# A change to a kernel

A Trainium2 kernel in Tile. Each change is traced through the code before it is run; then its result is given, and at the end why.

## The kernel

This version passes the check below. Parts that the changes do not touch are left out, as marked.

~~~python
from contextlib import ExitStack
import concourse.bass as bass
import concourse.tile as tile
from concourse import mybir
from concourse.masks import make_identity
from concourse._compat import with_exitstack
F32 = mybir.dt.float32
I32 = mybir.dt.int32
AF = mybir.ActivationFunctionType
ALU = mybir.AluOpType
AX = mybir.AxisListType
PSUM = bass.MemoryType.PSUM
def merge(*lists):
    order = [
        ((i + 0.5) / len(steps), n, i) for n, steps in enumerate(lists) for i in range(len(steps))
    ]
    for _, n, i in sorted(order):
        lists[n][i]()
@with_exitstack
def kernel_body(
    ctx: ExitStack,
    tc: tile.TileContext,
# ... lines 23 to 39 left out
):
    nc = tc.nc
    B, N, D = x.shape
    C, M = ctxT.shape[1], ctxT.shape[2]
    H, HD = 16, 16
    E, _, F = gate_w.shape
    KD = D // 128
    CW = C - 128
    NG = H // 4
    R_MAX, R_MASK = HD, HD + 1
    KC = 125
    NKC = M // KC
    NF = F // 128
    T = B * N
    TOP = 2
    BLK = 128
    CAP = T
    NBLK = TOP * T // BLK + E - 1
    BMAX = CAP // BLK
    FIRST = B - 5
    NA = -(-(TOP * FIRST * N - E * (BLK - 1)) // BLK)
    NB = NBLK - NA
    MAIN = NB - 3
    WB = 2 * F + D
    EPS = 1e-5
    BIG = 1e30
    PE, SP = mybir.EngineType.PE, mybir.EngineType.SP
    DVE, ACT = mybir.EngineType.DVE, mybir.EngineType.Activation
    POOL = mybir.EngineType.Pool
    const = ctx.enter_context(tc.tile_pool(name="const", bufs=1))
    small = ctx.enter_context(tc.tile_pool(name="small", bufs=2))
    wpool = ctx.enter_context(tc.tile_pool(name="w", bufs=1))
    dram = ctx.enter_context(tc.tile_pool(name="dram", bufs=1, space=bass.MemoryType.DRAM))
    normed = dram.tile([T, D], F32, name="normed", tag="normed")
    routed = dram.tile([E * CAP, 2], F32, name="routed", tag="routed")
    out_rows = out.rearrange("b n d -> (b n) d")
    bias_d = dram.tile([E, WB], F32, name="bias_d", tag="bias_d")
    wg = wpool.tile([128, E, KD, F], F32, name="wg", tag="wg")
    wu = wpool.tile([128, E, KD, F], F32, name="wu", tag="wu")
    wd = wpool.tile([128, E, NF, D], F32, name="wd", tag="wd")
    def load_w(e):
        return [
            lambda: nc.scalar.dma_start(
                out=wg[:, e], in_=gate_w[e].rearrange("(k p) f -> p k f", p=128)
            ),
            lambda: nc.scalar.dma_start(
                out=wu[:, e], in_=up_w[e].rearrange("(k p) f -> p k f", p=128)
            ),
            lambda: nc.scalar.dma_start(
                out=wd[:, e], in_=down_w[e].rearrange("(k p) d -> p k d", p=128)
            ),
        ]
    ident = const.tile([128, 128], F32)
    make_identity(nc, ident)
    mhalf = const.tile([128, 1], F32)
    nc.gpsimd.memset(mhalf, -0.5)
    tiny = const.tile([128, 1], F32)
    nc.gpsimd.memset(tiny, 1e-9)
    rwT = const.tile([128, KD, E], F32)
    ones = const.tile([128, 128], F32)
    nc.gpsimd.memset(ones, 1.0)
    ahead = const.tile([N, N], F32)
# ... lines 102 to 105 left out
    region = const.tile([128, E], F32)
    for e in range(E):
        nc.gpsimd.memset(region[:, e : e + 1], float(e * CAP))
    number_i = const.tile([N, B], I32)
    nc.gpsimd.iota(number_i, pattern=[[N, B]], base=0, channel_multiplier=1)
    number = const.tile([N, B], F32)
    nc.gpsimd.tensor_copy(number, number_i)
    lane_i = const.tile([128, 1], I32)
    nc.gpsimd.iota(lane_i, pattern=[[0, 1]], base=0, channel_multiplier=1)
    lane = const.tile([128, 1], F32)
    nc.gpsimd.tensor_copy(lane, lane_i)
    index_i = const.tile([128, NBLK], I32)
    nc.gpsimd.iota(index_i, pattern=[[1, NBLK]], base=0, channel_multiplier=0)
    index = const.tile([128, NBLK], F32)
    nc.gpsimd.tensor_copy(index, index_i)
    upto = const.tile([128, E, E], F32)
# ... lines 122 to 125 left out
    clear = const.tile([128, D], F32)
    nc.gpsimd.memset(clear, 0.0)
    counts = [const.tile([N, E], F32, name=f"counts{i}") for i in range(2)]
    nc.gpsimd.memset(counts[0], 0.0)
    with tc.tile_pool(name="lconst", bufs=1) as lc, tc.tile_pool(
        name="l2", bufs=2
    ) as l2, tc.tile_pool(name="pt", bufs=3) as ptp, tc.tile_pool(
        name="ps_s", bufs=2, space=PSUM
    ) as ps_s, tc.tile_pool(name="ps_m", bufs=3, space=PSUM) as ps_m, tc.tile_pool(
        name="ps_o", bufs=1, space=PSUM
    ) as ps_o, tc.manual_schedule(engines={PE, SP, DVE, ACT}), ExitStack() as room:
        ac = room.enter_context(tc.tile_pool(name="aconst", bufs=1))
        a2 = room.enter_context(tc.tile_pool(name="a2", bufs=2))
        early = ExitStack()
        early.enter_context(tc.manual_schedule(engines={POOL}))
        ctx_tiles, xas, xss = {}, {}, {}
        def load_wide(tile, rows, part, q=nc.sync):
            if part == 0:
                q.dma_start(out=tile[:, 0, :], in_=rows[:128])
            else:
                for i in range(2):
                    q.dma_start(out=tile[i * CW : (i + 1) * CW, 1, :], in_=rows[128:])
        def load_ctx(b, q=nc.sync):
            ctx_tiles[b] = a2.tile([128, 2, M], F32, name=f"c_{b}", tag="c", bufs=3)
            for part in range(2 if b else 0):
                load_wide(ctx_tiles[b], ctxT[b], part, q)
        def load_xa(b, q=nc.sync):
            xas[b] = a2.tile([N, D], F32, name=f"xa_{b}", tag="xa", bufs=3)
            q.dma_start(out=xas[b], in_=x[b])
        def load_xs(b):
            xss[b] = l2.tile([N, D], F32, name=f"xs_{b}", tag="xs", bufs=3)
            nc.sync.dma_start(out=xss[b], in_=x[b])
        mu = ac.tile([B, M], mybir.dt.uint8)
# ... lines 159 to 161 left out
        wk_sb = ac.tile([128, 2, D], F32)
# ... lines 163 to 166 left out
        wq_sb = ac.tile([128, KD, D], F32)
        nc.scalar.dma_start(out=wq_sb, in_=wq.rearrange("(k p) d -> p k d", p=128))
        load_wide(wk_sb, wk, 1, nc.scalar)
        table = ac.tile([128, 1], F32)
# ... lines 171 to 173 left out
        wv_sb = ac.tile([128, 2, D], F32)
        for part in range(2):
            load_wide(wv_sb, wv, part, nc.scalar)
        gates = const.tile([128, 2], F32)
        wo_sb = lc.tile([128, KD, D], F32)
        stage_b = ac.tile([128, 2, E * NF], F32, name="stage_b")
        def load_more():
            nc.sync.dma_start(out=gates[:, 0:1], in_=g_xattn.partition_broadcast(128))
            nc.sync.dma_start(out=gates[:, 1:2], in_=g_ffn.partition_broadcast(128))
            nc.sync.dma_start(out=wo_sb, in_=wo.rearrange("(k p) d -> p k d", p=128))
            nc.sync.dma_start(out=rwT, in_=routerT.rearrange("(k p) e -> p k e", p=128))
            nc.sync.dma_start(out=stage_b[:, 0, :], in_=gate_bT)
            nc.sync.dma_start(out=stage_b[:, 1, :], in_=up_bT)
            nc.sync.dma_start(out=bias_d[:, 2 * F :], in_=down_b)
            nc.sync.dma_start(
                out=routed.rearrange("(p r) w -> p (r w)", p=128),
                in_=clear[:, : E * CAP * 2 // 128],
            )
        id4 = ident.rearrange("p (r d) -> p r d", d=32)
        row_max = ac.tile([128, 1], F32)
        nc.vector.reduce_sum(row_max, id4[:, :, R_MAX], axis=AX.X)
        k_sb = [
            (lc if i == (B - 1) % 3 else ac).tile([128, NG, M], F32, name=f"k{i}")
            for i in range(3)
        ]
        v_sb = [
            (lc if i == (B - 1) % 2 else ac).tile([KC, NKC, H // 2, 3, HD], F32, name=f"v{i}")
            for i in range(2)
        ]
        q_sb = [ac.tile([128, NG, 2 * N], F32, name=f"q{i}") for i in range(2)]
        mt = ac.tile([N, NG, 4, 32], F32)
        def set_keys(i, copy):
            copy(
                k_sb[i].rearrange("p g m -> p (g m)"), row_max.to_broadcast([128, NG * M])
            )
        def set_queries(i):
            nc.gpsimd.tensor_copy(
                q_sb[i].rearrange("p g n -> p (g n)"), row_mask.to_broadcast([128, NG * 2 * N])
            )
        set_keys(0, nc.vector.tensor_copy)
        row_mask = ac.tile([128, 1], F32)
        nc.vector.reduce_sum(row_mask, id4[:, :, R_MASK], axis=AX.X)
        wqp = [ptp.tile([128, H, 32], F32, name=f"wqp{k}", tag="pt") for k in range(KD)]
        for k in range(KD):
            nc.gpsimd.memset(wqp[k], 0.0)
        scrap = lc.tile([1, 1], F32)
        iota_e = lc.tile([N, E], F32)
        valid = ac.tile([B, 1], F32)
        nc.vector.reduce_max(valid, mu, axis=AX.X)
        valid_b = ac.tile([B, 128], F32)
        nc.vector.tensor_copy(valid_b, valid.to_broadcast([B, 128]))
        low = ac.tile([B, 1], F32)
        nc.vector.tensor_scalar(low, valid, BIG, None, ALU.mult)
        warm = ps_m.tile([128, 512], F32, name="warm", tag="m")
        for _ in range(8):
            nc.tensor.matmul(warm[:, :128], lhsT=ident, rhs=ident, start=True, stop=True)
        vps = ps_m.tile([128, 512], F32, name="vps", tag="m")
        nc.tensor.transpose(vps[:, :B], valid_b, ident[:B, :B])
        q_scale = ac.tile([128, B], F32)
        mb = ac.tile([B, M], F32)
        tg = const.tile([128, 2], F32)
        def bias_rows():
            for i in range(2):
                bps = ps_m.tile([128, 512], F32, name=f"bps{i}", tag="m")
                nc.tensor.transpose(bps[: E * NF, :128], stage_b[:, i, :], ident)
                bsb = small.tile([E * NF, 128], F32, name=f"bsb{i}", tag=f"bsb{i}", bufs=1)
                nc.scalar.copy(bsb, bps[: E * NF, :128])
                nc.sync.dma_start(
                    out=bias_d[:, i * F : (i + 1) * F].rearrange("e (k p) -> e k p", p=128),
                    in_=bsb,
                )
        st = [{} for _ in range(B)]
        pairs = [{} for _ in range(B // 2)]
        def apart(ins, b, what):
            if b >= FIRST:
                tc.declare_no_dep(ins.ins, group=what + "_first", reason="rows of others")
                tc.add_to_no_dep_group(what + "_late", ins.ins)
        def first(ins, j, what):
            if j < NA:
                tc.declare_no_dep(ins.ins, group=what + "_late", reason="rows of others")
                tc.add_to_no_dep_group(what + "_first", ins.ins)
        def ln_stats(s, src):
            stats = small.tile([N, nc.vector.BN_STATS_DIM], F32, name="stats", tag="stats")
            nc.vector.bn_stats(stats, src)
            s["mv"] = small.tile([N, nc.vector.BN_AGGR_DIM], F32, name="mv", tag="mv", bufs=4)
            nc.vector.bn_aggr(s["mv"], stats)
            ve = small.tile([N, 1], F32, name="ve", tag="ve")
            nc.vector.tensor_scalar_add(ve, s["mv"][:, 1:2], EPS)
            s["rstd"] = small.tile([N, 1], F32, name="rstd", tag="rstd", bufs=4)
            nc.gpsimd.tensor_tensor(s["rstd"], ve, mhalf[:N], ALU.pow)
        def ln_apply(s, src, dst):
            nc.vector.tensor_scalar(
                dst, src, s["mv"][:, 0:1], s["rstd"], ALU.subtract, ALU.mult
            )
        def norm_a(b):
            ln_stats(st[b], xas[b])
        def norm_b(b):
            st[b]["xn"] = a2.tile([N, D], F32, name=f"xn_{b}", tag="xn")
            ln_apply(st[b], xas[b], st[b]["xn"])
        def turn_x(b):
            pr = pairs[b // 2]
            if b % 2 == 0:
                pr["xnT"] = a2.tile([128, KD, 2, N], F32, name=f"xnT_{b}", tag="xnT")
            ps = ps_m.tile([128, 512], F32, name=f"xt_{b}", tag="m")
# ... lines 278 to 289 left out
        def queries(b):
            pr, u = pairs[b // 2], b % 2
            ps = ps_m.tile([128, 512], F32, name=f"q_{b}", tag="m")
# ... lines 293 to 300 left out
            if u == 0:
                pr["qc"] = a2.tile([128, 2, 2 * N], F32, name=f"qc_{b}", tag="qc", bufs=1)
            nc.vector.tensor_copy(pr["qc"][:, u], ps[:, : 2 * N])
        def first_queries(u):
            q1 = pairs[0]["q1"] = q_sb[0]
            ps = ps_m.tile([128, 512], F32, name=f"fq_{u}", tag="m")
# ... lines 307 to 323 left out
        def spread_queries(b):
            if b % 2 == 0:
                return
            qc = pairs[b // 2]["qc"]
            q1 = pairs[b // 2]["q1"] = q_sb[b // 2 % 2]
            for r in range(4):
                for gh in range(2):
                    nc.sync.dma_start(
                        out=q1[32 * r : 32 * r + HD, gh : NG : 2, :],
                        in_=qc[64 * gh + 16 * r : 64 * gh + 16 * r + HD],
                    )
        def masks(b):
            for r in range(4):
                row = 32 * r + R_MASK
                nc.sync.dma_start(
                    out=k_sb[b % 3][row : row + 1],
                    in_=mb[b : b + 1].unsqueeze(1).to_broadcast([1, NG, M]),
                )
        def keys(b, j):
            c = ctx_tiles[b]
            if j == 0:
                st[b]["kc"] = a2.tile([128, 2, M], F32, name=f"kc_{b}", tag="kc", bufs=2)
            ps = st[b]["kp", j] = ps_m.tile([128, 512], F32, name=f"kp_{b}_{j}", tag="m")
            nc.tensor.matmul(
                ps[:, :M], lhsT=wk_sb[:, 0, j * 128 : (j + 1) * 128], rhs=c[:, 0, :],
                start=True, stop=False,
            )
        def keys_end(b):
            c = ctx_tiles[b]
            for j in range(2):
                rows = slice(j * CW, (j + 1) * CW)
                nc.tensor.matmul(
                    st[b]["kp", j][:, :M],
                    lhsT=wk_sb[rows, 1, j * 128 : (j + 1) * 128],
                    rhs=c[rows, 1, :],
                    start=False, stop=True,
                )
            for j in range(2):
                keys_out(b, j)
        def keys_out(b, j):
            ps = st[b]["kp", j]
            nc.scalar.copy(st[b]["kc"][:, j, :], ps[:, :M])
            if j == 1:
                spread_keys(b, 0)
                if b > 0:
                    spread_keys(b, 1)
        def spread_keys(b, gh, q=nc.sync):
            kt, kc = k_sb[b % 3], st[b]["kc"]
            for r in range(4):
                q.dma_start(
                    out=kt[32 * r : 32 * r + HD, gh : NG : 2, :],
                    in_=kc[64 * gh + 16 * r : 64 * gh + 16 * r + HD],
                )
        def values(b, chunks):
            ct = ctx_tiles[b]
            pss = []
            for c in chunks:
                ps = ps_m.tile([128, 512], F32, name=f"vp_{b}_{c}", tag="m")
# ... lines 382 to 385 left out
                )
            for i, (c, ps) in enumerate(zip(chunks, pss)):
                rows = slice(i * CW, (i + 1) * CW)
                nc.tensor.matmul(
# ... lines 390 to 399 left out
        def maxima(b, u):
            g, rp = divmod(u, 2)
            q1, kt = pairs[b // 2]["q1"], k_sb[b % 3]
            ps = ps_s.tile([128, 2, 512], F32, name=f"s_{b}_{u}", tag="s")
            def head(j):
                rows = slice(32 * (2 * rp + j), 32 * (2 * rp + j) + 32)
                nc.tensor.matmul(
                    ps[:N, j, :M],
                    lhsT=q1[rows, g, (b % 2) * N : (b % 2 + 1) * N],
                    rhs=kt[rows, g, :],
                    start=True,
                    stop=True,
                )
            def empty():
                nc.vector.reduce_max(
                    mt[:, g, 2 * rp : 2 * rp + 2, R_MAX], ps[:N, :, :M], axis=AX.X
                )
            return [lambda j=j: head(j) for j in range(2)], empty
        def q_less_max(b):
            ps = ps_m.tile([128, 512], F32, name=f"mt_{b}", tag="m")
# ... lines 420 to 425 left out
            st[b]["q2"] = l2.tile([128, NG, N], F32, name=f"q2_{b}", tag="q2")
# ... lines 427 to 432 left out
        def scores(b, u):
            c, rp = divmod(u, 2)
            q2, kt = st[b]["q2"], k_sb[b % 3]
            ps = ps_s.tile([128, 2, 512], F32, name=f"st_{b}_{u}", tag="s")
            def group(g):
                for j in range(2):
                    rows = slice(32 * (2 * rp + j), 32 * (2 * rp + j) + 32)
                    nc.tensor.matmul(
                        ps[:KC, j, g * N : (g + 1) * N],
                        lhsT=kt[rows, g, c * KC : (c + 1) * KC],
                        rhs=q2[rows, g, :],
                        start=True,
                        stop=True,
                    )
            def empty():
                pt = st[b][u] = ptp.tile([KC, 2, NG * N], F32, name=f"pt_{b}_{u}", tag="pt")
                nc.scalar.activation(pt, ps[:KC, :, : NG * N], AF.Exp)
            return [lambda g=g: group(g) for g in range(NG)], empty
        def both(i, first, second):
            units = [
                what(i + shift, u) for what, shift, u in (first, second) if 0 <= i + shift < B
            ]
            merge(*(steps for steps, _ in units))
            for _, empty in units:
                empty()
        def weighted(b, c):
            if c == 0:
                st[b]["o"] = ps_o.tile([128, 512], F32, name=f"o_{b}", tag="o")
# ... lines 461 to 472 left out
            if c == NKC - 1:
                st[b]["osb"] = l2.tile([128, NG * N], F32, name=f"osb_{b}", tag="osb", bufs=1)
                nc.scalar.copy(st[b]["osb"], o[:, : NG * N])
        def turn_o(b):
            s = st[b]
            ps = ps_m.tile([128, 512], F32, name=f"ot_{b}", tag="m")
# ... lines 479 to 483 left out
            rd = small.tile([N, H // 2, 2], F32, name="rd", tag="rd")
            nc.vector.reciprocal(rd, o4[:, :, 1:3, 0])
            s["on"] = l2.tile([N, H // 2, 2, HD], F32, name=f"on_{b}", tag="on", bufs=1)
# ... lines 487 to 492 left out
        def turn_on(b):
            s = st[b]
            ps = ps_m.tile([128, 512], F32, name=f"ont_{b}", tag="m")
            on = s["on"].rearrange("p h t d -> p (h t d)")
            for k in range(KD):
                nc.tensor.transpose(
                    ps[:, k * N : (k + 1) * N], on[:, k * 128 : (k + 1) * 128], ident[:N, :N]
                )
            s["onT"] = l2.tile([128, KD * N], F32, name=f"onT_{b}", tag="onT", bufs=1)
            nc.scalar.copy(s["onT"], ps[:, : KD * N])
        def project(b):
            s, xb = st[b], xss[b]
            ps = ps_m.tile([128, 512], F32, name=f"pr_{b}", tag="m")
# ... lines 506 to 518 left out
        def norm2(b):
            s = st[b]
            s["row"] = l2.tile([N, D], F32, name=f"row_{b}", tag="row")
            ln_apply(s, xss[b], s["row"])
            nc.sync.dma_start(out=normed[b * N : (b + 1) * N], in_=s["row"])
            s["ent"] = small.tile([N, TOP, 2], F32, name=f"ent_{b}", tag="ent", bufs=3)
            nc.gpsimd.tensor_copy(
                s["ent"][:, :, 0], number[:, b : b + 1].to_broadcast([N, TOP])
            )
        def turn_x2(b):
            s = st[b]
            ps = ps_m.tile([128, 512], F32, name=f"x2t_{b}", tag="m")
            for k in range(KD):
                nc.tensor.transpose(
                    ps[:, k * N : (k + 1) * N],
                    s["row"][:, k * 128 : (k + 1) * 128],
                    ident[:N, :N],
                )
            s["x2"] = l2.tile([128, KD * N], F32, name=f"x2_{b}", tag="x2", bufs=1)
            nc.scalar.copy(s["x2"], ps[:, : KD * N])
        def logits(b):
            s = st[b]
            lp = ps_m.tile([128, 512], F32, name=f"lg_{b}", tag="m")
# ... lines 542 to 546 left out
            mx = small.tile([N, 1], F32, name="mx", tag="mx")
            nc.vector.reduce_max(mx, lp[:N, :E], axis=AX.X)
            ex = small.tile([N, E], F32, name="ex", tag="ex")
            nc.vector.tensor_scalar(ex, lp[:N, :E], mx, None, ALU.subtract)
            s["exp_in"] = ex
        def logits_exp(b):
            s = st[b]
            s["ex"] = small.tile([N, E], F32, name="exx", tag="exx")
            nc.scalar.activation(s["ex"], s["exp_in"], AF.Exp)
        def choose(b):
            s = st[b]
            sm = small.tile([N, 1], F32, name="sm", tag="sm")
            nc.vector.reduce_sum(sm, s["ex"], axis=AX.X)
            nc.vector.reciprocal(sm, sm)
            pr = small.tile([N, E], F32, name="pr", tag="pr")
            nc.vector.tensor_scalar(pr, s["ex"], sm, None, ALU.mult)
            top = small.tile([N, 8], F32, name="top", tag="top")
            nc.vector.max(top, pr)
            which = small.tile([N, 8], mybir.dt.uint32, name="which", tag="which")
            nc.vector.max_index(which, top, pr)
            tot = small.tile([N, 1], F32, name="tot", tag="tot")
# ... lines 568 to 574 left out
            own = small.tile([N, TOP], F32, name="own", tag="own")
            nc.vector.tensor_copy(own, which[:, 0:TOP])
            s["ch"] = small.tile([N, TOP, E], F32, name="ch", tag="ch")
# ... lines 578 to 583 left out
            s["sel"] = small.tile([N, E], F32, name="sel", tag="sel")
            nc.vector.tensor_tensor(s["sel"], s["ch"][:, 0], s["ch"][:, 1], ALU.add)
        def place(b):
            s = st[b]
            pos = ps_m.tile([128, 512], F32, name=f"pos_{b}", tag="m")
# ... lines 589 to 593 left out
            at = small.tile([N, E], F32, name="at", tag="at")
            nc.vector.tensor_tensor(at, pos[:N, :E], region[:N], ALU.add)
            both = small.tile([N, TOP, E], F32, name="both", tag="both")
# ... lines 597 to 599 left out
            picked = small.tile([N, TOP], F32, name="picked", tag="picked")
            nc.vector.reduce_sum(picked, both, axis=AX.X)
            slot = small.tile([N, TOP], I32, name="slot", tag="slot")
# ... lines 603 to 633 left out
        def tm(t, m):
            return both, (scores, -1, t), (maxima, 0, m)
# ... lines 636 to 700 left out
        def row_counts():
            ps = ps_m.tile([128, 512], F32, name="cps", tag="m")
            nc.tensor.matmul(
                ps[:, :E], lhsT=ones[:N, :], rhs=counts[plan["n"] % 2], start=True, stop=True
            )
            return ps[:, :E]
        def sums_of(rows, factor, out, name):
            sums = lc.tile([128, E, E], F32, name=name)
            nc.vector.scalar_tensor_tensor(
                sums, upto, factor, rows.unsqueeze(1).to_broadcast([128, E, E]),
                ALU.mult, ALU.mult,
            )
            nc.vector.reduce_sum(out, sums, axis=AX.X)
        def whole_blocks(nb, count, most, name):
            more = lc.tile([128, E, most], F32, name=name)
            full = [128, E, most]
            nc.vector.scalar_tensor_tensor(
                more,
                index[:, 1 : most + 1].unsqueeze(1).to_broadcast(full),
                float(BLK),
                count.unsqueeze(2).to_broadcast(full),
                ALU.mult,
                ALU.is_le,
            )
            nc.vector.reduce_sum(nb, more, axis=AX.X)
        first_a = lc.tile([128, NA], I32)
        expert_a = lc.tile([128, NA], I32)
        base_a = lc.tile([128, E], F32)
        taken = lc.tile([128, E], F32)
        behind = lc.tile([128, E], F32)
        nb_a = lc.tile([128, E], F32)
        end_a = lc.tile([128, E], F32)
        begin_a = lc.tile([128, E], F32)
        past_a = lc.tile([128, NA, E], F32)
        own_a = lc.tile([128, NA, E], F32)
        at_a = lc.tile([128, NA], F32)
# ... lines 737 to 739 left out
            def rows():
                plan["n"] = FIRST
                pa["count"] = row_counts()
# ... lines 743 to 772 left out
        def plan_taken():
            nc.vector.tensor_scalar(behind, begin_a, float(NA), None, ALU.min)
            nc.vector.scalar_tensor_tensor(
                taken, end_a, float(NA), behind, ALU.min, ALU.subtract
            )
            nc.vector.scalar_tensor_tensor(
                behind, taken, float(BLK), region, ALU.mult, ALU.add
            )
        bs = [{} for _ in range(NBLK)]
        ents = lc.tile([BLK, NBLK, 2], F32, name="ents")
        toks = lc.tile([BLK, NBLK], I32, name="toks")
        LEAD = 4
        columns = {"a": (first_a, expert_a)}
        def of_block(j):
            return ("a", j) if j < NA else ("b", j - NA)
        def load_list(j):
            which, n = of_block(j)
            at = nc.values_load(
                columns[which][0][0:1, n : n + 1],
                engines=[SP], min_val=0, max_val=E * CAP - BLK,
            )
            first(
                nc.sync.dma_start(out=ents[:, j, :], in_=routed[bass.ds(at, BLK), :]), j, "lists"
            )
        def tokens(j, n):
            nc.vector.tensor_copy(toks[:, j : j + n], ents[:, j : j + n, 0])
        def gather(j):
            bs[j]["x"] = ptp.tile([BLK, D], F32, name=f"x_{j}", tag="x", bufs=LEAD + 1)
            nc.gpsimd.indirect_dma_start(
                out=bs[j]["x"],
                out_offset=None,
                in_=normed[: FIRST * N] if j < NA else normed,
                in_offset=bass.IndirectOffsetOnAxis(toks[:, j : j + 1], 0),
            )
# ... lines 807 to 839 left out
        rp = room.enter_context(tc.tile_pool(name="rows", bufs=3))
        hp = room.enter_context(tc.tile_pool(name="h", bufs=2))
        room.enter_context(tc.manual_schedule(engines={POOL}))
        def load_bias(j):
            which, n = of_block(j)
            ex = nc.values_load(
                columns[which][1][0:1, n : n + 1], engines=[SP], min_val=0, max_val=E - 1
            )
            bs[j]["b"] = rp.tile([BLK, WB], F32, name=f"b_{j}", tag="b", bufs=4)
            nc.sync.dma_start(
                out=bs[j]["b"],
                in_=bias_d[bass.ds(ex, 1)].partition_broadcast(BLK).rearrange("p o w -> p (o w)"),
            )
        FULL, LAST = NA + E, NA + MAIN
        pp = room.enter_context(tc.tile_pool(name="plan", bufs=1))
        E2 = 2 * E
        def column(name, n=1, d=None, dtype=F32):
            return pp.tile([128, n] if d is None else [128, n, d], dtype, name=name)
# ... lines 858 to 869 left out
        tos = pp.tile([BLK, E], I32, name="tos")
        row_i, row_n = column("row_i", BLK, dtype=I32), column("row_n", BLK)
        nc.gpsimd.iota(row_i, pattern=[[1, BLK]], base=0, channel_multiplier=0)
        V = nc.vector
        def by_column(t):
            return t.unsqueeze(1).to_broadcast([128, NB, E2])
        def by_part(t):
            return t.unsqueeze(2).to_broadcast([128, NB, E2])
        def plan_lanes():
            V.tensor_copy(row_n, row_i)
            V.tensor_scalar(sizes[:, E:], region, 0.0, float(BLK), ALU.mult, ALU.add)
        def plan_rest():
            def rows():
                plan["n"] = B
                V.tensor_copy(count, row_counts())
            def experts():
                parts = [128, NB, 2, E]
                V.tensor_tensor(
                    work.rearrange("p n (h e) -> p n h e", e=E),
                    own.rearrange("p n (h e) -> p n h e", e=E),
                    index[:, :E].unsqueeze(1).unsqueeze(1).to_broadcast(parts),
                    ALU.mult,
                )
            return [
                rows,
                lambda: whole_blocks(whole_n, count, BMAX, "more_b"),
                lambda: V.tensor_tensor(sized[:, E:], whole_n, taken, ALU.subtract),
                lambda: V.scalar_tensor_tensor(
                    rest, whole_n, -float(BLK), count, ALU.mult, ALU.add
                ),
                lambda: V.tensor_scalar(sized[:, :E], rest, 0.0, None, ALU.is_gt),
                lambda: sums_of(sized[:, :E], 1.0, ends[:, :E], "sums_r"),
                lambda: sums_of(sized[:, E:], 1.0, ends[:, E:], "sums_w"),
                lambda: V.tensor_scalar(
                    ends[:, E:], ends[:, E:], ends[:, E - 1 : E], None, ALU.add
                ),
                lambda: V.tensor_tensor(begins, ends, sized, ALU.subtract),
                lambda: V.tensor_scalar(over, ends[:, E2 - 1 :], -float(MAIN), None, ALU.add),
                lambda: V.tensor_tensor(own, by_column(begins), by_part(where), ALU.is_le),
                lambda: V.tensor_tensor(work, by_column(ends), by_part(where), ALU.is_le),
                lambda: V.tensor_tensor(own, own, work, ALU.subtract),
                lambda: V.scalar_tensor_tensor(
                    bases[:, :E], whole_n, float(BLK), region, ALU.mult, ALU.add
                ),
                lambda: V.tensor_copy(bases[:, E:], behind),
                lambda: V.scalar_tensor_tensor(
                    bases, begins, -float(BLK), bases, ALU.mult, ALU.add
                ),
                lambda: V.scalar_tensor_tensor(
                    work, by_part(where), float(BLK), by_column(bases), ALU.mult, ALU.add
                ),
                lambda: V.tensor_tensor(work, work, own, ALU.mult),
                lambda: V.reduce_sum(at, work, axis=AX.X),
                lambda: V.tensor_copy(first_b, at),
                experts,
                lambda: V.reduce_sum(expert, work, axis=AX.X),
                lambda: V.tensor_copy(expert_b, expert),
                lambda: V.tensor_tensor(work, own, by_column(sizes), ALU.mult),
                lambda: V.reduce_sum(left, work, axis=AX.X),
                lambda: V.tensor_scalar(here, left, lane, None, ALU.is_gt),
                lambda: V.tensor_scalar(over_i, over, 0.0, None, ALU.max),
            ]
        pending = []
        def targets(j, n):
            m = slice(j - NA, j - NA + n)
            V.tensor_tensor(ents[:, j : j + n, 1], ents[:, j : j + n, 1], here[:, m], ALU.mult)
            if j < FULL:
                u = hp.tile([BLK, 2], F32, name=f"u_{j}", tag="u")
                V.scalar_tensor_tensor(
                    u, ents[:, j : j + n, 0], lane, left[:, m], ALU.subtract, ALU.add
                )
                behind_it = [
                    hp.tile([BLK, BLK], F32, name=f"bi_{j}_{i}", tag="bi", bufs=4)
                    for i in range(n)
                ]
                for i, t in enumerate(behind_it):
                    V.tensor_scalar(t, row_n, u[:, i : i + 1], None, ALU.is_ge)
                pending.append((j, n, behind_it))
        def aim():
            for j, n, behind_it in pending:
                m = slice(j - NA, j - NA + n)
                ps = ps_o.tile([128, 512], F32, name=f"ai_{j}", tag="o")
                for i, t in enumerate(behind_it):
                    nc.tensor.matmul(
                        ps[:, i * E : (i + 1) * E], lhsT=t, rhs=here[:, :E], start=True, stop=True
                    )
                other = hp.tile([BLK, 2], F32, name=f"ot_{j}", tag="ot")
                for i in range(n):
                    k = j - NA + i
                    V.scalar_tensor_tensor(
                        other[:, i : i + 1], ps[:, i * E + k : i * E + k + 1], lane, left[:, k : k + 1],
                        ALU.add, ALU.subtract,
                    )
                own_t = hp.tile([BLK, 2], F32, name=f"ow_{j}", tag="ow")
                V.tensor_tensor(own_t, ents[:, j : j + n, 0], other, ALU.subtract)
                V.tensor_tensor(own_t, own_t, here[:, m], ALU.mult)
                V.tensor_tensor(tos[:, m], own_t, other, ALU.add)
            pending.clear()
        def turn(j):
            s = bs[j]
            ps = ps_m.tile([128, 512], F32, name=f"bx_{j}", tag="m")
            for k in range(KD):
                nc.tensor.transpose(
                    ps[:, k * BLK : (k + 1) * BLK], s["x"][:, k * 128 : (k + 1) * 128], ident
                )
            s["xT"] = rp.tile([128, KD, BLK], F32, name=f"xT_{j}", tag="xT")
            nc.scalar.copy(s["xT"].rearrange("p k n -> p (k n)"), ps[:, : KD * BLK])
        def gate(j):
            s = bs[j]
            which, n = of_block(j)
            s["e"] = nc.values_load(
                columns[which][1][0:1, n : n + 1], engines=[PE], min_val=0, max_val=E - 1
            )
            s["ps"] = ps_s.tile([128, 2, 512], F32, name=f"gu_{j}", tag="s")
            product(j, 0, wg)
        def product(j, i, w):
            s = bs[j]
            for k in range(KD):
                nc.tensor.matmul(
                    s["ps"][:, i, :F],
                    lhsT=s["xT"][:, k, :],
                    rhs=w[:, bass.ds(s["e"], 1), k, :].rearrange("p o f -> p (o f)"),
                    start=(k == 0),
                    stop=(k == KD - 1),
                )
        def up(j):
            product(j, 1, wu)
            gated(j)
            upped(j)
        def with_bias(j, i):
            s = bs[j]
            nc.vector.tensor_tensor(
                s["gu"][:, i], s["ps"][:, i, :F], s["b"][:, i * F : (i + 1) * F], ALU.add
            )
        def gated(j):
            s = bs[j]
            s["gu"] = hp.tile([BLK, 2, F], F32, name=f"gu_{j}", tag="gu")
            with_bias(j, 0)
            s["sg"] = hp.tile([BLK, F], F32, name=f"sg_{j}", tag="sg")
            nc.scalar.activation(s["sg"], s["gu"][:, 0], AF.Tanh, scale=0.5)
        def upped(j):
            s = bs[j]
            with_bias(j, 1)
            gu, sg = s["gu"], s["sg"]
            nc.vector.scalar_tensor_tensor(sg, sg, 1.0, gu[:, 0], ALU.add, ALU.mult)
            s["h"] = hp.tile([BLK, F], F32, name=f"h_{j}", tag="h")
            nc.vector.tensor_tensor(s["h"], sg, gu[:, 1], ALU.mult)
            s["pb"] = hp.tile([BLK, D], F32, name=f"pb_{j}", tag="pb", bufs=3)
            nc.scalar.activation(
                s["pb"], s["b"][:, 2 * F :], AF.Copy, scale=ents[:, j, 1:2]
            )
        def turn_h(j):
            s = bs[j]
            ps = ps_m.tile([128, 512], F32, name=f"ht_{j}", tag="m")
            for f in range(NF):
                nc.tensor.transpose(
                    ps[:, f * BLK : (f + 1) * BLK], s["h"][:, f * 128 : (f + 1) * 128], ident
                )
            s["hT"] = hp.tile([128, NF, BLK], F32, name=f"hT_{j}", tag="hT")
            nc.scalar.activation(
                s["hT"].rearrange("p k n -> p (k n)"), ps[:, : NF * BLK], AF.Copy, scale=0.5
            )
        def down(j):
            s = bs[j]
            pd = ps_m.tile([128, 512], F32, name=f"pd_{j}", tag="m")
            for f in range(NF):
                nc.tensor.matmul(
                    pd[:, :D],
                    lhsT=s["hT"][:, f, :],
                    rhs=wd[:, bass.ds(s["e"], 1), f, :].rearrange("p o d -> p (o d)"),
                    start=(f == 0),
                    stop=(f == NF - 1),
                )
            y = hp.tile([BLK, D], F32, name=f"y_{j}", tag="y", bufs=6)
            nc.vector.scalar_tensor_tensor(
                y, pd[:, :D], ents[:, j, 1:2], s["pb"], ALU.mult, ALU.add
            )
            dest = out_rows[: FIRST * N] if j < NA else out_rows
            to = tos[:, j - NA : j - NA + 1] if NA <= j < FULL else toks[:, j : j + 1]
            nc.gpsimd.indirect_dma_start(
                out=dest,
                out_offset=bass.IndirectOffsetOnAxis(to, 0),
                in_=y,
                in_offset=None,
                compute_op=ALU.add,
            )
        listed = [0]
        def others(j):
            aim()
            if 0 <= j + 4 < LAST:
                load_bias(j + 4)
            for _ in range(2):
                if 0 < listed[0] < min(LAST, j + LEAD + 6):
                    load_list(listed[0])
                    listed[0] += 1
            ahead_j = j + LEAD
            if NA + 4 <= ahead_j < LAST and (ahead_j - NA) % 2 == 0:
                tokens(ahead_j, min(2, LAST - ahead_j))
                targets(ahead_j, min(2, LAST - ahead_j))
            if LEAD <= ahead_j < NA or NA + 4 <= ahead_j < LAST:
                gather(ahead_j)
            if j > 0:
                down(j - 1)
        pieces = [lambda: turn(0)]
        for j in range(LAST - 1):
            def begin(j=j):
                gate(j)
                turn(j + 1)
                if j > 0:
                    turn_h(j - 1)
            pieces += [begin, lambda j=j: up(j), lambda j=j: others(j)]
        def ending():
            j = LAST - 1
            gate(j)
            gated(j)
            turn_h(j - 1)
            product(j, 1, wu)
            upped(j)
            down(j - 1)
            turn_h(j)
            down(j)
        pieces.append(ending)
        def blocks(n):
            for _ in range(n):
                pieces.pop(0)()
        def exps(u):
            for step in (unit := scores(B - 1, u))[0]:
                step()
            unit[1]()
        for j in range(4):
            load_bias(j)
        fetch(B)
        plan_lanes()
        choose(B - 4)
        blocks(1)
        exps(0)
        turn_o(B - 2)
        turn_x2(B - 3)
        blocks(1)
        exps(1)
        place(B - 4)
        blocks(1)
        turn_on(B - 2)
        exps(2)
        weighted(B - 1, 0)
        logits(B - 3)
        blocks(1)
        logits_exp(B - 3)
        exps(3)
        project(B - 2)
        blocks(1)
        exps(4)
        norm2(B - 2)
        weighted(B - 1, 1)
        blocks(1)
        choose(B - 3)
        exps(5)
        blocks(1)
        turn_x2(B - 2)
        blocks(1)
        weighted(B - 1, 2)
        place(B - 3)
        blocks(1)
        turn_o(B - 1)
        blocks(1)
        logits(B - 2)
        blocks(1)
        logits_exp(B - 2)
        turn_on(B - 1)
        blocks(2)
        choose(B - 2)
        project(B - 1)
        blocks(2)
        norm2(B - 1)
        place(B - 2)
        blocks(2)
        turn_x2(B - 1)
        blocks(2)
        logits(B - 1)
        blocks(1)
        logits_exp(B - 1)
        blocks(1)
        choose(B - 1)
        blocks(2)
        place(B - 1)
        plan_taken()
        blocks(1)
        steps = plan_rest()
        for n in (7, 7, 6):
            for _ in range(n):
                steps.pop(0)()
            if n == 6:
                for j in range(4):
                    load_list(NA + j)
                listed[0] = NA + 4
            blocks(1)
        for i, step in enumerate(steps):
            if i == 4:
                tokens(NA, 2)
                gather(NA)
                gather(NA + 1)
            step()
        blocks(2)
        targets(NA, 2)
        blocks(1)
        tokens(NA + 2, 2)
        targets(NA + 2, 2)
        gather(NA + 2)
        gather(NA + 3)
        while pieces:
            blocks(1)
        def more(k):
            j = LAST + k
            with tc.If(over_n > k):
                load_list(j)
                load_bias(j)
                tokens(j, 1)
                gather(j)
                turn(j)
                gate(j)
                up(j)
                turn_h(j)
                down(j)
                if j + 1 < NBLK:
                    more(k + 1)
        over_n = nc.values_load(over_i[0:1, 0:1], min_val=0, max_val=NB - MAIN)
        more(0)
def kernel(**inputs):
    import numpy as np
    import concourse.bacc as bacc
    from concourse.bass_utils import run_bass_kernel_spmd
    def bias_rows(a):
        e, f = a.shape
        return a.reshape(e * f // 128, 128).T
    a = {k: np.asarray(v) for k, v in inputs.items()}
    given = {
        "x": a["x"],
        "ctxT": a["ctx_768"].transpose(0, 2, 1),
        "mask": a["mask_BxS2_bf1"].view(np.uint8),
        "g_xattn": a["g_xattn"],
        "g_ffn": a["g_ffn"],
        "wq": a["L0_xattn_Wq"],
        "wk": a["L0_xattn_Wk"],
        "wv": a["L0_xattn_Wv"],
        "wo": a["L0_xattn_Wo"],
        "routerT": a["L0_ffn_router_w"].T,
        "gate_w": a["L0_ffn_gate_w"],
        "gate_bT": bias_rows(a["L0_ffn_gate_b"]),
        "up_w": a["L0_ffn_up_w"],
        "up_bT": bias_rows(a["L0_ffn_up_b"]),
        "down_w": a["L0_ffn_down_w"],
        "down_b": a["L0_ffn_down_b"],
    }
    nc = bacc.Bacc("TRN2", target_bir_lowering=False, num_devices=1)
    arrays, args = {}, []
    for name, v in given.items():
        v = np.ascontiguousarray(v)
        arrays[f"in_{name}_dram"] = v
        args.append(
            nc.dram_tensor(
                f"in_{name}_dram", v.shape, mybir.dt.from_np(v.dtype), kind="ExternalInput"
            ).ap()
        )
    args.append(nc.dram_tensor("out_dram", a["x"].shape, F32, kind="ExternalOutput").ap())
    with tile.TileContext(nc) as tc:
        kernel_body(tc, *args)
    r = run_bass_kernel_spmd(nc, [arrays], core_ids=[0])
    return r.results[0]["out_dram"]
~~~

## The check

Each version is built for the chip and then run in the instruction-level simulator with its race detector on. The run must end, and the outputs must be finite and agree with the reference within bounds. A version can fail by a data race, a semaphore race, a deadlock, NaN or inf, wrong values, a read of memory that it has not written, or a refusal by the build. The simulator fills memory that was never written with NaN and refuses most reads of bytes that still belong to an earlier tile. Tile gives a tile its slot at its first write; tiles of one tag take their slots in the order in which the code first writes them, while other ready work may be reordered; a deadlock over slots is found when the kernel is built. The race detector takes semaphore waits and drains, with what follows from them, as order. Queue order serves between TensorE's matmuls and transposes, except in the row-tile case below; on another engine it does not order a compute instruction's write after an earlier compute instruction's read, whatever the distance. It also counts as data races, when nothing orders them, two engines on one PSUM bank and 32-partition quadrant, reads included; two matmuls from different row tiles of one tiling mode into one bank and quadrant; and two Pool instructions in which different Q7 cores both read or both write the same 16 partitions, the cores being counted from each operand's start partition. A wait on an engine's compute instruction covers its earlier compute instructions. Most reads of SBUF or PSUM bytes last written under another tensor's name are refused, padding included.

## Change 1, to the kernel above

~~~diff
--- before.py
+++ after.py
@@ -1155,21 +1155,21 @@
         plan_taken()
         blocks(1)
         steps = plan_rest()
-        for n in (7, 7, 6):
+        for n, then in (7, 1), (7, 2), (6, 1):
             for _ in range(n):
                 steps.pop(0)()
             if n == 6:
                 for j in range(4):
                     load_list(NA + j)
                 listed[0] = NA + 4
-            blocks(1)
+            blocks(then)
         for i, step in enumerate(steps):
             if i == 4:
                 tokens(NA, 2)
                 gather(NA)
                 gather(NA + 1)
             step()
-        blocks(2)
+        blocks(1)
         targets(NA, 2)
         blocks(1)
         tokens(NA + 2, 2)
~~~

### Trace

1. The diff in order.
   - `for n, then in (7, 1), (7, 2), (6, 1):` adds a piece count to each group of plan steps.
   - `blocks(then)` replaces `blocks(1)`, so the second group is followed by two pieces.
   - `blocks(2)` before `targets(NA, 2)` becomes `blocks(1)`.
   - No shape, tag or engine changes. Only the position of popped pieces relative to `steps`, the four `load_list` calls, `tokens(NA, 2)` and two gathers moves.

2. Which pieces move. `pieces` holds `turn(0)` at index 0, then `begin(j)`, `up(j)`, `others(j)` at 3j+1, 3j+2, 3j+3. The `blocks` counts through the one after `plan_taken()` are 1,1,1,1,1,1,1,1,1,1,1,2,2,2,2,1,1,2,1, total 24, so indices 0 to 23 are gone.
   - Before: index 24 `others(7)` after 7 steps, 25 `begin(8)` after 14, 26 `up(8)` after 20, then all remaining steps, then 27 `others(8)` and 28 `begin(9)`.
   - After: `others(7)` after 7, `begin(8)` and `up(8)` after 14, `others(8)` after 20, the remaining steps, then `begin(9)`.
   - Pieces total 5 before `targets` in both, so later positions agree.

3. Plan steps by number. 1 is `rows`, 2 `whole_blocks`, 10 `over`, 19 `reduce_sum(at, ...)`, 20 `V.tensor_copy(first_b, at)`. The remaining seven are `experts`, `reduce_sum(expert, ...)`, `V.tensor_copy(expert_b, expert)`, `work`, `left`, `here`, `over_i`. After 20 steps `first_b` is written and `expert_b` is not.

4. `up(8)` moved ahead of six steps: does it touch plan data? It uses `ents[:, 8, 1:2]`, `bs[8]["b"]`, `wu` and PSUM tag "s". With block 8 below `NA` (step 6), none comes from steps 15 to 20. DVE merely interleaves differently, and Tile places the waits. This closes.

5. `others(8)` moved ahead of seven steps. Its parts:
   - `aim()`: `pending` is empty, since the first `targets` comes later in both versions.
   - `load_list(listed[0])`: `listed[0]` is already `NA + 4`, and the column read is `first_b`, written in step 20. This closes.
   - `down(7)`: block 7 scatters through `toks`, independent of the plan.
   - `load_bias(12)`: reads `columns[which][1]`, which is `expert_a` if 12 < `NA`, otherwise `expert_b` column `12 - NA`.

6. Is `NA` above 12? The shapes are not printed. `others(7)` calls `load_bias(11)` after only seven steps in the passing version, so `NA` is at least 12. Evidence for the upper side: tag "x" has `bufs=LEAD + 1`, five slots. With `NA` = 12, `gather(11)` falls in `others(7)`, and `gather(12)` and `gather(13)` come before `others(8)`. After `begin(9)` turns block 10, `gather(14)` and `gather(15)` make exactly 11 to 15 live, five tiles. With `NA` = 13, block 12 would be gathered in `others(8)` after blocks 13 and 14, and `gather(16)` would wait for `turn(11)`, legal but out of order. The cap `j + LEAD + 6` = 18 at j = 8 also admits exactly lists 16 and 17 for `NA` = 12.

7. The size formula allows it: with E = 8, N = 64, B = 24, `2 * 19 * 64 - 8 * 127` = 1416, divided by 128 and rounded up is 12. This shows consistency, not proof; steps 6 and 7 make 12 the likely value.

8. Following `NA` = 12 through the new order. `load_bias(12)` issues `nc.values_load(columns["b"][1][0:1, 0:1], engines=[SP], ...)`. Its only writer in the printed code is `V.tensor_copy(expert_b, expert)`, step 23, now later in the code than the read. SP and DVE are in `tc.manual_schedule`, so they follow code order. Tile's dependency for that pair becomes write after read, and no earlier write exists to wait for. `expert_b` therefore has no value when SP loads it, and `bass.ds(ex, 1)` selects a bias row from it. The left-out lines around `column` might hold an initial write, but none is printed.

9. Remaining places. `tokens(NA, 2)` and both gathers keep their place after the list loads. Moving `others(8)` ahead of them leaves `down(7)`'s scatter before the gathers on Pool, with different tiles. `begin(9)` turns block 10, gathered long before. PSUM tags "s" and "m" keep the same sequence of blocks. These close.

10. Forecast: the one access whose producer falls behind it is `load_bias(12)` on `expert_b`. If `NA` is 12, this is met on every schedule as a read of a tile never written. If `NA` is 13 or more, that load reads `expert_a` and nothing else found here breaks. The slot arithmetic favours 12.

Verdict before the run: it reads memory that it has not written, or goes out of bounds (chance of passing: 17 in 100).

### Result

The version read memory that it had not written, or went out of bounds.

~~~text
RuntimeError: Attempt to read data for sbuf tensor expert_b_4919 (id: 677) accessed memory that's potentially conflicting with
  - xnT_12_2660 (line 276, id: 401)
~~~

## Trying a fix

Step 8 found it: `load_bias(12)` reads `expert_b` before plan step 23 writes it. The message names `expert_b_4919` (id 677), whose bytes last belonged to `xnT_12_2660` (line 276, id 401). Steps 21 to 23 must precede `others(8)`; the piece positions can stay.

~~~diff
--- before.py
+++ after.py
@@ -1156,5 +1156,5 @@
         blocks(1)
         steps = plan_rest()
-        for n, then in (7, 1), (7, 2), (6, 1):
+        for n, then in (7, 1), (7, 2), (6, 0), (3, 1):
             for _ in range(n):
                 steps.pop(0)()
@@ -1165,5 +1165,5 @@
             blocks(then)
         for i, step in enumerate(steps):
-            if i == 4:
+            if i == 1:
                 tokens(NA, 2)
                 gather(NA)
~~~

Lists 12 to 15 still load after step 20, then steps 21 to 23 write `expert_b` before `others(8)` reads it. Four steps remain, so `i == 1` keeps `tokens(NA, 2)` and both gathers before step 25, as before. The x, b and y slots were released by earlier pieces. The remaining risk is an ordering in left-out lines, or a pool schedule that sees `down(7)` ahead of the gathers; both look small. Chance of passing: 91 in 100.

The patched version passed the check.

The run confirms that with steps 21 to 23 ahead of `others(8)` the check passes; the patched version was not run on a chip. This cures the fault and keeps the 1, 2, 1 pieces and the single piece before `targets(NA, 2)`. It gives up only `others(8)` preceding those three steps. `if i == 4` has to change because four steps remain, so `i == 4` would never come; no run tested either hunk alone.

## Why change 1 failed

The rule that decides is write before read. SP and DVE follow code order, and Tile makes a load wait only for writes that stand before it in the code. In the kernel before the change, `others(8)` came after all 27 plan steps, which protected the load.

On a chip (not run) the code gives the load no wait for the later write either, so leftover bits would select the bias row.

The trace in hindsight. Steps 5 and 8 decided it. The result settles step 6's doubt: a read of `expert_b` by block 12 puts `NA` at 12 at most, and `load_bias(11)`, passing after seven plan steps, puts it at 12 at least. Step 7's B = 24 was an example rather than a reading; tag "xnT" inherits two slots, so a leftover `xnT_12` likely means a smaller B. Step 8 left open a write in the lines around `column`; the result shows none that protected the read. Step 6's five-slot argument was supporting evidence only, and its case for `NA` = 13 was not run.

To carry over. When a change moves a queued piece of work ahead of planning steps, evaluate its look-ahead index against the boundary where the table switches (here `j + 4` against `NA`), and check that the step writing that table's column still comes first.
